# A change to a kernel

A Trainium2 kernel in raw Bass. Each change is traced through the code before it is run; then its result is given, and at the end why.

## The inputs

From the reference program:

~~~python
kernel_name = 'mk_flamingo_gated_d1_seqx_r2_308a24'
~~~

The reference program's inputs, by name, type and shape:

~~~text
x: float32 [4, 1024, 512]
ctx_768: float32 [4, 2048, 384]
g_xattn: float32 [1]
g_ffn: float32 [1]
L0_xattn_Wq: float32 [512, 512]
L0_xattn_bq: float32 [512]
L0_xattn_Wk: float32 [384, 512]
L0_xattn_bk: float32 [512]
L0_xattn_Wv: float32 [384, 512]
L0_xattn_bv: float32 [512]
L0_xattn_Wo: float32 [512, 512]
L0_xattn_bo: float32 [512]
L0_ffn_ln_gamma: float32 [512]
L0_ffn_ln_beta: float32 [512]
L0_ffn_fc1_q: int32 [512, 2048]
L0_ffn_fc1_scales: float32 [4, 2048]
L0_ffn_fc1_bias: float32 [2048]
L0_ffn_fc2_q: int32 [2048, 512]
L0_ffn_fc2_scales: float32 [16, 512]
L0_ffn_fc2_bias: float32 [512]
~~~

## The kernel

This version passes the check below. Parts that the changes do not touch are left out, as marked.

~~~python
from contextlib import ExitStack
import concourse.bass as bass
from concourse import mybir
ALU = mybir.AluOpType
ACT = mybir.ActivationFunctionType
AX_X = mybir.AxisListType.X
F32 = mybir.dt.float32
F32R = mybir.dt.float32r
I32 = mybir.dt.int32
P = 128
BANK = 512
HEADS = 16
D = 32
# ... lines 14 to 17 left out
def need(eng, sem, value):
    if isinstance(value, int) and value <= 0:
        return
    eng.wait_ge(sem, value)
# ... lines 22 to 31 left out
    for base in range(first):
        for slot in range(unroll):
            step(base, slot)
    with eng.Fori(first, bodies - last) as base:
        for slot in range(unroll):
# ... lines 37 to 39 left out
class Core:
# ... lines 41 to 43 left out
    def sb(self, ctx, name, shape, dt=F32):
        return ctx.enter_context(self.nc.sbuf_tensor(name, shape, dt))
    def sem(self, ctx, name):
        return ctx.enter_context(self.nc.semaphore(name))
# ... lines 48 to 55 left out
def project_queries(k, A, x, wq, bq, qT_d):
    nc, ps = k.nc, k.ps
    B, SQ, C = x.shape
    KT = C // P
    CH = B * SQ // BANK
    PER = SQ // BANK
# ... lines 62 to 64 left out
    with ExitStack() as ctx:
        sb = lambda name, shape, dt=F32: k.sb(ctx, "pq_" + name, shape, dt)
        sem = lambda name: k.sem(ctx, "pq_" + name)
# ... lines 68 to 102 left out
        block = ctx.enter_context(nc.Block())
        @block.gpsimd
# ... lines 105 to 122 left out
        @block.sync
# ... lines 124 to 145 left out
        @block.tensor
# ... lines 147 to 172 left out
        @block.scalar
# ... lines 174 to 195 left out
        @block.vector
# ... lines 197 to 242 left out
def project_keys_values(k, A, ctx_in, wk, bk, wv, bv, kT_d, v_d):
    nc, ps = k.nc, k.ps
    B, SK, CK = ctx_in.shape
# ... lines 246 to 248 left out
    PER = SK // BANK
    TT = BANK // P
    OUT = MT + TT
    rows = ctx_in.rearrange("b (t p) c -> (b t) p c", p=P)
    with ExitStack() as ctx:
        sb = lambda name, shape, dt=F32: k.sb(ctx, "kv_" + name, shape, dt)
        sem = lambda name: k.sem(ctx, "kv_" + name)
# ... lines 256 to 286 left out
        block = ctx.enter_context(nc.Block())
        @block.gpsimd
# ... lines 289 to 294 left out
        @block.sync
        def _(sp):
            def step(base, slot):
                par = slot % 2
                if (s := at(base, slot, 0, PER, CH)) is not None:
                    need(sp, c_turned, KT * (s - 1))
                    sp.dma_start(c_in[par][:, :, :], rows[bass.ds(TT * s, TT)].rearrange("t p c -> p t c")) \
# ... lines 302 to 323 left out
        @block.tensor
# ... lines 325 to 363 left out
        @block.scalar
# ... lines 365 to 371 left out
                if (c := at(base, slot, 1, 2, CH)) is not None:
                    par = (slot - 1) % 2
                    need(act, stored[par], 48 * (base + (slot - 1) // 2))
                    need(act, bound_done, 2 * MT * (c - 1))
                    if isinstance(c, int) and c == 0:
                        act.wait_ge(w_in, 64)
                    for m in range(MT):
                        need(act, kv_done, OUT * c + m + 1)
                        act.activation(k_hi[par][:, m, :], ps[:, 4 + m, :], ACT.Identity, bias=k_bias[:, m:m + 1]) \
                            .then_inc(khi_done, 1)
            run_steps(act, step, CH, 2, first=2, tail=1)
        @block.vector
        def _(dve):
            def prepare_weights():
                dve.wait_ge(w_in, 64)
                for i in range(2):
                    dve.tensor_copy(w_hi[i][:, :, :], w[i][:, :, :]).then_inc(setup, 1)
                for i in range(2):
                    dve.wait_ge(setup, i + 1)
                    dve.tensor_tensor(w_lo[i][:, :, :], w[i][:, :, :], w_hi[i][:, :, :].bitcast(F32),
                                      ALU.subtract).then_inc(setup, 1)
            def step(base, slot):
                if (s := at(base, slot, 0, 2, CH)) is not None:
                    need(dve, kv_done, OUT * (s - 1))
                    for kt in range(KT):
                        need(dve, chi_done, KT * s + kt + 1)
                        dve.tensor_tensor(cT_lo[slot][:, kt, :], ps[:, kt, :], cT_hi[slot][:, kt, :].bitcast(F32),
                                          ALU.subtract).then_inc(clo_done, 1)
                    if isinstance(s, int) and s == 0:
                        prepare_weights()
                if (c := at(base, slot, 1, 2, CH)) is not None:
                    par = (slot - 1) % 2
                    need(dve, stored[par], 48 * (base + (slot - 1) // 2))
                    for m in range(MT):
                        dve.wait_ge(khi_done, MT * c + m + 1)
                        hi = k_hi[par][:, m, :].bitcast(F32)
                        dve.scalar_tensor_tensor(k_lo[par][:, m, :], ps[:, 4 + m, :], k_bias[:, m:m + 1], hi,
                                                 ALU.add, ALU.subtract).then_inc(klo_done, 1)
                        need(dve, finite_done, MT * c + m)
                        dve.scalar_tensor_tensor(A["not_finite"][:, :], hi, 0.0, A["not_finite"][:, :], ALU.mult,
                                                 ALU.add).then_inc(finite_done, 1)
                    for t in range(TT):
                        dve.wait_ge(kv_done, OUT * c + MT + t + 1)
                        dve.tensor_tensor(v_out[par][:, :, D * t:D * (t + 1)],
                                          ps[:, 4 + t, :].rearrange("p (h d) -> p h d", d=D),
                                          v_bias[:, :].rearrange("p (h d) -> p h d", d=D), ALU.add) \
                            .then_inc(v_done, 1)
            run_steps(dve, step, CH, 2, first=2, tail=1)
            dve.wait_ge(finite_done, MT * CH)
            dve.wait_ge(bound_done, 2 * MT * CH)
            dve.tensor_reduce(ends[:, 0:1], A["q_sq_sum"][:, :], AX_X, ALU.max).then_inc(path, 1)
            dve.tensor_reduce(ends[:, 1:2], A["k_sq_sum"][:, :], AX_X, ALU.max).then_inc(path, 1)
            dve.tensor_reduce(ends[:, 3:4], A["not_finite"][:, :], AX_X, ALU.add).then_inc(path, 1)
            dve.memset(one_row[:, :], 1.0).then_inc(path, 1)
            dve.wait_ge(path, 4)
            dve.tensor_tensor(ends[:, 2:3], ends[:, 3:4], ends[:, 3:4], ALU.not_equal).then_inc(path, 1)
            dve.wait_ge(path_pe, 1)
            dve.tensor_reduce(found[:, 0:3], ps[0:1, 0, 0:3 * P].rearrange("p (i n) -> p i n", n=P), AX_X,
                              ALU.max).then_inc(path, 1)
            dve.wait_ge(path, 6)
            dve.tensor_tensor(pick[:, 0:1], found[:, 0:1], found[:, 1:2], ALU.mult).then_inc(path, 1)
            dve.wait_ge(path, 7)
            dve.tensor_scalar(pick[:, 1:2], pick[:, 0:1], (0.99 * CLAMP / D) ** 2, None, ALU.is_gt).then_inc(path, 1)
            dve.tensor_scalar(pick[:, 2:3], found[:, 2:3], -CLAMP, CLAMP, ALU.mult, ALU.add).then_inc(path, 1)
            dve.wait_ge(path, 9)
            dve.tensor_tensor(A["clip_path"][:, :], pick[:, 1:2], found[:, 2:3], ALU.max).then_inc(path, 1)
            dve.wait_ge(path_pe, 2)
            dve.tensor_copy(A["clip_high"][:, :], ps[:, 1, 0:1]).then_inc(path, 1)
            dve.wait_ge(path, 11)
            dve.tensor_scalar(A["clip_low"][:, :], A["clip_high"][:, :], -1.0, None, ALU.mult).then_inc(path, 1)
def attend(k, A, shape, qT_d, kT_d, v_d, oT_d, sum_d, inv_d, w1_raw, fc1_q, fc1_scales, w1_loaded):
    nc, ps = k.nc, k.ps
    B, SQ, SK = shape
    N_HEADS = B * HEADS
    HALVES = SQ // BANK
    QT = BANK // P
    PER_HEAD = HALVES * QT
    BUFS = 3
    UNROLL = BUFS * PER_HEAD
    BODY = UNROLL // QT
# ... lines 452 to 458 stand in the diff
    GP_ADDS = 5
    PARTS = 3 * D
    assert SK == 4 * BANK and HALVES == 2 and KVT == 16
    assert BODY * KVT % RING == 0
    def key_bank(lane, kv):
        return 4 + (KVT * lane + kv) % RING
    def unit_at(base, slot, lag):
        if at(base, slot, lag, UNROLL, STEPS) is None:
            return None, None, None
        return BODY * base + (slot - lag) // QT, (slot - lag) // QT % BODY, (slot - lag) % QT
    with ExitStack() as ctx:
        sb = lambda name, shape, dt=F32: k.sb(ctx, "at_" + name, shape, dt)
        sem = lambda name: k.sem(ctx, "at_" + name)
        k_stack = [sb(f"k_stack{i}", [P, SK], F32R) for i in range(BUFS)]
        q_stack = [sb(f"q_stack{i}", [P, SQ], F32R) for i in range(BUFS)]
        v_head = [sb(f"v_head{i}", [P, KVT, D]) for i in range(BUFS)]
        probT = [sb(f"probT{i}", [P, KVT, BANK]) for i in range(2)]
        gp_sum = [sb(f"gp_sum{i}", [P, 2, BANK]) for i in range(2)]
        half_max = sb("half_max", [P, BODY * QT, 2])
        row_max = sb("row_max", [P, QT])
        neg_pair = sb("neg_pair", [P, QT, 2])
        neg_lo = sb("neg_lo", [P, QT, 1])
        neg = sb("neg", [P, D], F32R)
        turned = [sb(f"turned{i}", [P, D]) for i in range(HALVES)]
        partial = sb("partial", [P, BANK])
        result = [sb(f"result{i}", [P, BANK]) for i in range(2)]
        ident_r = sb("ident_r", [P, P], F32R)
        ones = sb("ones", [P, D])
        ones_wide = sb("ones_wide", [P, BANK])
        clipped = sb("clipped", [P, 2 * BANK])
        wide = sb("wide", [P, 2, QT, P], F32R)
        neg_rows = [sb(f"neg_rows{i}", [P, BANK]) for i in range(2)]
        shifted = [sb(f"shifted{i}", [P, BANK]) for i in range(2)]
        const = sem("const")
        qk_loaded = [sem(f"qk_loaded{i}") for i in range(BUFS)]
        v_loaded = [sem(f"v_loaded{i}") for i in range(BUFS)]
# ... lines 495 to 501 stand in the diff
        clip_done = sem("clip_done")
        shift_done = sem("shift_done")
        exp_done = sem("exp_done")
        gp_added = sem("gp_added")
        pv_done = sem("pv_done")
        partial_done = sem("partial_done")
        partial_read = sem("partial_read")
        fold_done = sem("fold_done")
        gather_done = sem("gather_done")
        stored = [sem(f"stored{i}") for i in range(2)]
        sums_in = sem("sums_in")
        inverted = sem("inverted")
        block = ctx.enter_context(nc.Block())
        EARLY = N_HEADS - HEADS
        early_sums = [t[0:EARLY * HALVES, :] for t in (clipped[:, 0:BANK], clipped[:, BANK:2 * BANK], ones_wide)]
        def by_path(eng, steps):
            clipping = eng.value_load(A["clip_path"][0:1, 0:1], min_val=0, max_val=1)
            with eng.If(clipping > 0):
                steps(eng, True)
            with eng.Else():
                steps(eng, False)
        @block.gpsimd
        def _(pool):
            def step(base, lane):
                unit = BODY * base + lane
                if isinstance(unit, int) and unit >= UNITS:
                    return
                pairs = probT[lane % 2]
                need(pool, fold_done, unit - 1)
                pool.wait_ge(exp_done, KVT * unit + 4)
                pool.tensor_tensor(gp_sum[lane % 2][:, :, :], pairs[:, 0:2, :], pairs[:, 2:4, :], ALU.add) \
                    .then_inc(gp_added, 1)
                for i in range(1, GP_ADDS):
                    pool.wait_ge(exp_done, KVT * unit + 2 * i + 4)
                    pool.wait_ge(gp_added, GP_ADDS * unit + i)
                    pool.tensor_tensor(gp_sum[lane % 2][:, :, :], gp_sum[lane % 2][:, :, :],
                                       pairs[:, 2 * i + 2:2 * i + 4, :], ALU.add).then_inc(gp_added, 1)
            pool.memset(ones[:, :], 1.0).then_inc(const, 1)
            pool.memset(ones_wide[:, :], 1.0).then_inc(const, 1)
            run_steps(pool, step, UNITS, BODY, first=1)
        @block.sync
        def _(sp):
            def lay_out_maxima(head, slot, half):
                unit = HALVES * head + half
                sp.wait_ge(split_done, SPLITS * (unit + 1))
                rows = q_stack[slot][PARTS:PARTS + 2, BANK * half:BANK * (half + 1)].bitcast(F32) \
# ... lines 548 to 554 stand in the diff
                    r = bass.ds(D * n, D)
                    for g in range(3):
                        rows = slice(D * g, D * (g + 1))
                        sp.dma_start(q_stack[slot][rows, :].bitcast(F32), qT_d[g // 2][r, :]) \
                            .then_inc(qk_loaded[slot], 16)
                        sp.dma_start(k_stack[slot][rows, :].bitcast(F32), kT_d[g % 2][r, :]) \
                            .then_inc(qk_loaded[slot], 16)
                    need(sp, pv_done, HALVES * (n - BUFS + 1))
                    sp.dma_start(v_head[slot][:, :, :].rearrange("p t d -> p (t d)"),
                                 v_d[bass.ds(n, 1)].rearrange("h p n -> (h p) n")).then_inc(v_loaded[slot], 16)
                if (n := at(base, slot, 2, BUFS, N_HEADS)) is not None:
                    lay_out_maxima(n, (slot - 2) % BUFS, 1)
                if (n := at(base, slot, BUFS, BUFS, N_HEADS)) is not None:
                    last = isinstance(n, int) and n == N_HEADS - 1
                    for half in range(HALVES):
                        if last and half == 0:
                            load_early_sums()
                        if last and half == 1:
                            sp.wait_ge(inverted, 3)
                            sp.dma_start(inv_d[0:EARLY, :].rearrange("h (a n) -> (h a) n", n=BANK), early_sums[0]) \
                                .then_inc(sums_in, 16)
                        sp.wait_ge(gather_done, HALVES * n + half + 1)
                        cols = slice(BANK * half, BANK * (half + 1))
                        sp.dma_start(oT_d[bass.ds(D * n, D), cols], result[half][0:D, :]).then_inc(stored[half], 16)
                        for i in range(3):
                            sp.dma_start(sum_d[i][bass.ds(n, 1), cols], result[half][D * (i + 1):D * (i + 1) + 1, :]) \
                                .then_inc(stored[half], 16)
                if (n := at(base, slot, 1, BUFS, N_HEADS)) is not None:
                    lay_out_maxima(n, (slot - 1) % BUFS, 0)
            def load_early_sums():
                for half in range(HALVES):
                    sp.wait_ge(stored[half], 64 * EARLY)
                sp.wait_ge(const, 4 + 2 * BUFS)
                sp.wait_ge(max_done, 2 * STEPS)
                for i in range(3):
# ... lines 590 to 597 stand in the diff
            def scores(base, slot, n):
                s = at(base, slot, 0, UNROLL, STEPS)
                if s is None:
                    return
                buf = slot // PER_HEAD
                rows = slice(P * (slot % PER_HEAD), P * (slot % PER_HEAD + 1))
                if n == 0 and slot % PER_HEAD == 0:
                    pe.wait_ge(qk_loaded[buf], 96 * base + 96)
                if n % 2 == 0:
                    need(pe, max_done, 2 * (s - 1) + n // 2 + 1)
                mm = pe.matmul(ps[:, n, :], q_stack[buf][0:PARTS, rows],
                               k_stack[buf][0:PARTS, BANK * n:BANK * (n + 1)], start=True, stop=True)
                if n % 2:
                    mm.then_inc(score_done, 1)
            def keys(base, slot, i):
                unit, lane, r = unit_at(base, slot, KEYS)
                if unit is None:
                    return
# ... lines 616 to 622 stand in the diff
                q = BANK * (lane % HALVES)
                pe.matmul(ps[:, key_bank(lane, kv), :],
                          k_stack[buf][0:rows, P * kv:P * (kv + 1)], q_stack[buf][0:rows, q:q + BANK],
                          start=True, stop=True).then_inc(tile_done, 1)
            def spread_maxima(base, slot):
                unit, lane, r = unit_at(base, slot, TURN)
                if unit is None or r or not clipping:
                    return
                pe.wait_ge(split_done, SPLITS * (unit + 1))
                need(pe, gather_done, unit - 1)
                for t in range(QT):
                    cols = slice(P * t, P * (t + 1))
                    for part in range(2):
                        mm = pe.matmul(ps[:, 7, cols], wide[:, part, t, :], ident_r[:, :],
                                       start=(part == 0), stop=(part == 1))
                mm.then_inc(row_turned, 1)
            def values(base, slot, lag, rounds):
                unit, lane, r = unit_at(base, slot, lag)
                if unit is None or r:
                    return
                buf = lane // HALVES
                pe.wait_ge(exp_done, KVT * unit + 4 * rounds[-1] + 4)
                if rounds[0] == 0:
                    n_loads = (BODY * base + (slot - lag) // QT) // HALVES // BUFS if isinstance(base, int) else \
                        base + (slot - lag) // UNROLL
                    pe.wait_ge(v_loaded[buf], 16 * n_loads + 16)
                    need(pe, gather_done, unit)
                    if clipping and not (isinstance(unit, int) and unit + 1 >= UNITS):
                        pe.wait_ge(row_copied, unit + 2)
                for r in rounds:
                    for g in range(4):
                        mm = pe.matmul(ps[D * g:D * (g + 1), 7, :], v_head[buf][:, 4 * r + g, :],
                                       probT[lane % 2][:, 4 * r + g, :], start=(r == 0), stop=(r == QT - 1))
                if rounds[-1] == QT - 1:
                    mm.then_inc(pv_done, 1)
            def fold_values(base, slot):
                unit, lane, r = unit_at(base, slot, SUMS)
                if unit is None or r:
                    return
                pe.wait_ge(partial_done, unit + 1)
                pe.matmul(ps[0:D, 7, :], A["fold"][:, :], partial[:, :], start=True, stop=True)
                for g in range(1, 4):
                    mm = pe.matmul(ps[D * g:D * (g + 1), 7, :], ones[:, :], probT[lane % 2][:, KVT - 5 + g, :],
                                   start=True, stop=False)
                mm.then_inc(partial_read, 1)
            def last_sums(base, slot):
                unit, lane, r = unit_at(base, slot, FOLD)
                if unit is None or r:
                    return
                pe.wait_ge(gp_added, GP_ADDS * (unit + 1))
                for g, tile in ((1, probT[lane % 2][:, KVT - 1, :]), (2, gp_sum[lane % 2][:, 0, :]),
                                (3, gp_sum[lane % 2][:, 1, :])):
                    mm = pe.matmul(ps[D * g:D * (g + 1), 7, :], ones[:, :], tile, start=False, stop=True)
# ... lines 676 to 683 stand in the diff
                values(base, slot, PV[1], (2, 3))
# ... lines 685 to 692 stand in the diff
        def _(pe):
            pe.wait_ge(const, 4 + 2 * BUFS)
            by_path(pe, pe_steps)
        def act_steps(act, clipping):
            def exps(base, slot, i):
                unit, lane, r = unit_at(base, slot, KEYS)
                if unit is None:
                    return
                kv = 4 * r + i
                if kv == 0:
                    need(act, fold_done, unit - 1)
                    need(act, gp_added, GP_ADDS * (unit - 1))
                if clipping:
                    act.wait_ge(shift_done, KVT * unit + kv + 1)
                    src = shifted[kv % 2][:, :]
                else:
                    act.wait_ge(tile_done, KVT * unit + kv + 1)
                    src = ps[:, key_bank(lane, kv), :]
                act.activation(probT[lane % 2][:, kv, :], src, ACT.Exp).then_inc(exp_done, 1)
            def copy_maxima(base, slot):
                unit, lane, r = unit_at(base, slot, TURN)
                if unit is None or r or not clipping:
                    return
                act.wait_ge(row_turned, unit + 1)
                need(act, shift_done, KVT * (unit - 1))
                act.copy(neg_rows[lane % 2][:, :], ps[:, 7, :]).then_inc(row_copied, 1)
            def copy_partial(base, slot):
                unit, lane, r = unit_at(base, slot, PV[1])
                if unit is None or r:
                    return
                act.wait_ge(pv_done, unit + 1)
                need(act, partial_read, unit)
                act.copy(partial[:, :], ps[:, 7, :]).then_inc(partial_done, 1)
            def gather(base, slot):
                unit, lane, r = unit_at(base, slot, FOLD)
                if unit is None or r:
                    return
                act.wait_ge(fold_done, unit + 1)
                heads_before = (BODY * base + (slot - FOLD) // QT) // HALVES if isinstance(base, int) else \
                    BUFS * base + (slot - FOLD) // PER_HEAD
                need(act, stored[lane % 2], 64 * heads_before)
                act.copy(result[lane % 2][:, :], ps[:, 7, :]).then_inc(gather_done, 1)
            def step(base, slot):
                exps(base, slot, 0)
                exps(base, slot, 1)
                copy_partial(base, slot)
                copy_maxima(base, slot)
                gather(base, slot)
                exps(base, slot, 2)
                exps(base, slot, 3)
            run_steps(act, step, STEPS, UNROLL, first=1, tail=TAIL)
        @block.scalar
        def _(act):
            act.dma_start(w1_raw[1][:, :, :], fc1_q.rearrange("(k p) n -> p k n", p=P)).then_inc(w1_loaded, 16)
            act.dma_start(w1_raw[0][:, :], fc1_scales.rearrange("k n -> (k n)").partition_broadcast(P)) \
                .then_inc(w1_loaded, 16)
            by_path(act, act_steps)
        def dve_steps(dve, clipping):
            def maxima(slot, s, half):
                dve.wait_ge(score_done, 2 * s + half + 1)
                dst = half_max[:, slot, half:half + 1]
                src = ps[:, 2 * half:2 * half + 2, :].rearrange("p b n -> p (b n)")
                if clipping:
                    need(dve, max_done, 2 * s + half)
                    dve.tensor_scalar(clipped[:, :], src, A["clip_high"][:, 0:1], None, ALU.min, ALU.max,
                                      accum_out=dst).then_inc(max_done, 1)
                else:
                    dve.tensor_reduce(dst, src, AX_X, ALU.max).then_inc(max_done, 1)
            def split_maxima(base, slot):
                if slot % QT != QT - 1 or at(base, slot, 0, UNROLL, STEPS) is None:
                    return
                unit, first = BODY * base + slot // QT, slot - (QT - 1)
                n = SPLITS * unit
                half = slot // QT % HALVES
                pair = half_max[:, first:first + QT, :]
                dve.wait_ge(max_done, 2 * QT * (unit + 1))
                need(dve, split_done, n)
                if clipping:
                    dve.scalar_tensor_tensor(row_max[:, :], pair[:, :, 0], A["clip_low"][:, 0:1], pair[:, :, 1],
                                             ALU.max, ALU.max).then_inc(split_done, 1)
                    dve.wait_ge(split_done, n + 1)
                    need(dve, row_turned, unit)
                    dve.tensor_scalar(neg[:, 0:QT], row_max[:, :], -1.0, None, ALU.mult).then_inc(split_done, 1)
                    dve.wait_ge(split_done, n + 2)
                    dve.scalar_tensor_tensor(neg[:, QT:2 * QT], row_max[:, :], -1.0, neg[:, 0:QT].bitcast(F32),
                                             ALU.mult, ALU.subtract).then_inc(split_done, 1)
                    dve.wait_ge(split_done, n + 3)
                    for part in range(2):
                        dve.tensor_copy(wide[:, part, :, :], neg[:, QT * part:QT * (part + 1)].bitcast(F32).unsqueeze(2)
                                        .to_broadcast([P, QT, P])).then_inc(split_done, 1)
                else:
                    dve.tensor_reduce(neg_pair[:, :, 0], pair, AX_X, ALU.max, negate=True).then_inc(split_done, 1)
                    dve.tensor_reduce(neg_pair[:, :, 1].bitcast(F32R), pair, AX_X, ALU.max).then_inc(split_done, 1)
                    dve.tensor_reduce(neg[:, 0:QT], pair, AX_X, ALU.max, negate=True).then_inc(split_done, 1)
                    dve.wait_ge(split_done, n + 2)
                    dve.tensor_reduce(neg_lo[:, :, 0], neg_pair[:, :, :], AX_X, ALU.add).then_inc(split_done, 1)
# ... lines 789 to 795 stand in the diff
                if unit is None or not clipping:
                    return
                kv = 4 * r + i
                n = KVT * unit + kv
                dve.wait_ge(tile_done, n + 1)
                need(dve, exp_done, n - 1)
                dve.tensor_scalar(shifted[kv % 2][:, :], ps[:, key_bank(lane, kv), :],
                                  A["clip_high"][:, 0:1], A["clip_low"][:, 0:1], ALU.min, ALU.max) \
                    .then_inc(clip_done, 1)
                dve.wait_ge(clip_done, n + 1)
                dve.wait_ge(row_copied, unit + 1)
                dve.tensor_tensor(shifted[kv % 2][:, :], shifted[kv % 2][:, :], neg_rows[lane % 2][:, :],
                                  ALU.add).then_inc(shift_done, 1)
            def step(base, slot):
                s = at(base, slot, 0, UNROLL, STEPS)
                if s is not None:
                    maxima(slot, s, 0)
                shift(base, slot, 0)
                shift(base, slot, 1)
                if s is not None:
                    maxima(slot, s, 1)
                split_maxima(base, slot)
                shift(base, slot, 2)
                shift(base, slot, 3)
            run_steps(dve, step, STEPS, UNROLL, first=1, tail=TAIL if clipping else 0)
        @block.vector
        def _(dve):
            dve.tensor_copy(ident_r[:, :], A["ident"][:, :]).then_inc(const, 1)
            dve.memset(neg[:, :].bitcast(F32), 0.0).then_inc(const, 1)
            dve.wait_ge(const, 4)
            for stack in k_stack:
                for n in range(SK // BANK // 2):
                    dve.tensor_copy(stack[PARTS:PARTS + 2, 2 * BANK * n:2 * BANK * (n + 1)].rearrange(
                        "p (a n) -> p a n", a=2), ones_wide[PARTS:PARTS + 2, :].unsqueeze(1)
                        .to_broadcast([2, 2, BANK])).then_inc(const, 1)
            by_path(dve, dve_steps)
            dve.wait_ge(sums_in, 48)
            for i in range(1, 3):
                need(dve, inverted, i - 1)
                dve.tensor_tensor(early_sums[0], early_sums[0], early_sums[i], ALU.add).then_inc(inverted, 1)
            dve.wait_ge(inverted, 2)
            dve.reciprocal(early_sums[0], early_sums[0]).then_inc(inverted, 1)
def restore_weight(dve, temp, codes, scales, restored):
    dve.scalar_tensor_tensor(temp, codes, -ZERO_POINT, scales, ALU.add, ALU.mult).then_inc(restored, 1)
def second_norm_roots(act, A, small, tiles, end, root):
    act.wait_ge(end, 2)
    act.activation(small[:, 1, :], small[:, 0, :], ACT.Sqrt, bias=A["eps"][:, 0:1]).then_inc(root, 1)
    act.wait_ge(end, 5)
    act.activation(A["root2"][:, tiles], small[:, 4, :], ACT.Sqrt, bias=A["eps"][:, 0:1]).then_inc(root, 1)
def second_norm_coefs(dve, A, small, tiles, end, root):
    dve.tensor_copy(small[:, 0, :], A["mv_all"][:, tiles, 1]).then_inc(end, 1)
    dve.tensor_copy(A["mean1"][:, tiles], A["mv_all"][:, tiles, 0]).then_inc(end, 1)
    dve.wait_ge(root, 1)
    dve.reciprocal(small[:, 2, :], small[:, 1, :]).then_inc(end, 1)
    dve.wait_ge(end, 3)
    dve.tensor_tensor(small[:, 3, :], small[:, 0, :], small[:, 2, :], ALU.mult).then_inc(end, 1)
    dve.wait_ge(end, 4)
    dve.tensor_tensor(small[:, 4, :], small[:, 3, :], small[:, 2, :], ALU.mult).then_inc(end, 1)
    dve.wait_ge(root, 2)
    dve.reciprocal(small[:, 5, :], A["root2"][:, tiles]).then_inc(end, 1)
    dve.tensor_scalar(A["keep2"][:, tiles], A["root2"][:, tiles], A["tanhs"][:, 1:2], None, ALU.mult).then_inc(end, 1)
    dve.wait_ge(end, 6)
    dve.tensor_tensor(A["norm12"][:, tiles], small[:, 2, :], small[:, 5, :], ALU.mult).then_inc(end, 1)
def project_out(k, A, x, oT_d, sum_d, inv_d, wo, bo, g_attn, g_ffn, x1_d, x_keep, w1_raw, w1, w1_loaded, ff_in):
    nc, ps = k.nc, k.ps
    B, SQ, C = x.shape
    KT, TT = C // P, BANK // P
    CH = B * SQ // BANK
    STORED = CH - 2
    PER = SQ // BANK
    x_rows = x.rearrange("b (t p) c -> (b t) p c", p=P)
    gamma, beta, b1, b2 = ff_in
    with ExitStack() as ctx:
        sb = lambda name, shape, dt=F32: k.sb(ctx, "po_" + name, shape, dt)
        sem = lambda name: k.sem(ctx, "po_" + name)
        w_hi = sb("w_hi", [P, KT, C], F32R)
        w_lo = sb("w_lo", [P, KT, C], F32R)
        gates = sb("gates", [P, 2])
        bias_raw = sb("bias_raw", [2, C])
        bias_hi = sb("bias_hi", [2, C], F32R)
# ... lines 876 to 914 left out
        block = ctx.enter_context(nc.Block())
# ... lines 916 to 919 left out
        @block.gpsimd
# ... lines 921 to 927 left out
        @block.sync
        def _(sp):
            def load_outputs(s):
                batch, half, par = s // PER, s % PER, s % 2
                cols = slice(BANK * half, BANK * (half + 1))
# ... lines 933 to 979 left out
        @block.tensor
# ... lines 981 to 996 left out
        @block.scalar
# ... lines 998 to 1011 left out
        @block.vector
# ... lines 1013 to 1078 left out
def feed_forward(k, A, x1_d, x_in, raws, weights, fc2_q, fc2_scales, out):
# ... lines 1080 to 1092 left out
    with ExitStack() as ctx:
        sb = lambda name, shape, dt=F32: k.sb(ctx, "ff_" + name, shape, dt)
        sem = lambda name: k.sem(ctx, "ff_" + name)
# ... lines 1096 to 1129 left out
        block = ctx.enter_context(nc.Block())
        COEFS, NORM, TURN = 5, 6, 10
# ... lines 1132 to 1152 left out
        @block.sync
# ... lines 1154 to 1179 left out
        @block.tensor
        def _(pe):
            def step(base, slot):
                if (s := at(base, slot, 0, UNROLL, STEPS)) is not None:
# ... lines 1184 to 1197 left out
                    if TURN <= f < TURN + KT and (c := next_chunk(base, slot)) is not None:
                        turn(pe, c, f - TURN)
# ... lines 1200 to 1226 left out
        @block.scalar
        def _(act):
            def step(base, slot):
                if (s := at(base, slot, 0, UNROLL, STEPS)) is not None:
# ... lines 1231 to 1240 left out
                    if TURN <= f < TURN + KT and (c := next_chunk(base, slot)) is not None:
                        shape_h(act, c, f - TURN)
# ... lines 1243 to 1247 left out
        @block.gpsimd
# ... lines 1249 to 1255 left out
        @block.vector
        def _(dve):
# ... lines 1258 to 1291 left out
            def step(base, slot):
                if (s := at(base, slot, 0, UNROLL, STEPS)) is not None:
# ... lines 1294 to 1308 left out
                    if c is not None:
# ... lines 1310 to 1315 left out
                        if TURN <= f < TURN + KT:
                            split_h(par, c, f - TURN)
# ... lines 1318 to 1340 left out
def gated_cross_attention_block(nc, x, ctx_768, g_xattn, g_ffn, wq, bq, wk, bk, wv, bv, wo, bo,
                                ln_gamma, ln_beta, fc1_q, fc1_scales, fc1_bias, fc2_q, fc2_scales, fc2_bias, out):
    B, SQ, C = x.shape
# ... lines 1344 to 1399 left out
~~~

## The check

Each version is built for the chip and then run in the instruction-level simulator with its race detector on. The run must end, and the outputs must be finite and agree with the reference within bounds. A version can fail by a data race, a semaphore race, a deadlock, NaN or inf, wrong values, a read of memory that it has not written, or a refusal by the build. The simulator fills memory that was never written with NaN and refuses most reads of bytes that still belong to an earlier tile.

## Change 1, to the kernel above

~~~diff
--- before.py
+++ after.py
@@ -452,7 +452,7 @@
     STEPS = N_HEADS * PER_HEAD
     UNITS = N_HEADS * HALVES
     KVT = SK // P
-    TURN, KEYS, PV, SUMS, FOLD = 6, 7, (10, 11), 12, 13
+    TURN, KEYS, PV, SUMS, FOLD = 7, 8, (11, 12), 13, 14
     TAIL = FOLD + 1 - QT
     RING = 3
     SPLITS = 6
@@ -495,7 +495,7 @@
         score_done = sem("score_done")
         max_done = sem("max_done")
         split_done = sem("split_done")
-        row_loaded = sem("row_loaded")
+        row_loaded = [sem(f"row_loaded{i}") for i in range(HALVES)]
         row_turned = sem("row_turned")
         row_copied = sem("row_copied")
         tile_done = sem("tile_done")
@@ -548,7 +548,7 @@
                     .rearrange("w (t g r) -> w t g r", t=QT, g=P // D)
                 for g in range(P // D):
                     block = turned[half][D * g:D * g + 2 * QT, :]
-                    sp.dma_start(rows[:, :, g, :], block).then_inc(row_loaded, 16)
+                    sp.dma_start(rows[:, :, g, :], block).then_inc(row_loaded[half], 16)
             def step(base, slot):
                 if (n := at(base, slot, 0, BUFS, N_HEADS)) is not None:
                     need(sp, tile_done, HALVES * KVT * (n - BUFS + 1))
@@ -590,8 +590,8 @@
                     sp.dma_start(early_sums[i], sum_d[i][0:EARLY, :].rearrange("h (a n) -> (h a) n", n=BANK)) \
                         .then_inc(sums_in, 16)
             run_steps(sp, step, N_HEADS, BUFS, first=2, tail=BUFS)
-            sp.wait_ge(row_loaded, 64 * UNITS)
             for half in range(HALVES):
+                sp.wait_ge(row_loaded[half], 64 * N_HEADS)
                 sp.wait_ge(stored[half], 64 * N_HEADS)
             sp.wait_ge(sums_in, 64)
         def pe_steps(pe, clipping):
@@ -616,7 +616,7 @@
                 kv = 4 * r + i
                 buf, rows = lane // HALVES, PARTS if clipping else PARTS + 2
                 if kv == 0:
-                    pe.wait_ge(row_loaded, 64 * (unit + 1))
+                    pe.wait_ge(row_loaded[lane % HALVES], 64 * (BUFS * base + (slot - KEYS) // PER_HEAD + 1))
                     if clipping:
                         pe.wait_ge(row_copied, unit + 1)
                 need(pe, exp_done, KVT * unit + kv - RING + 1)
@@ -676,8 +676,8 @@
                 mm.then_inc(fold_done, 1)
             def step(base, slot):
                 scores(base, slot, 0)
+                scores(base, slot, 1)
                 keys(base, slot, 0)
-                scores(base, slot, 1)
                 keys(base, slot, 1)
                 spread_maxima(base, slot)
                 values(base, slot, PV[0], (0, 1))
@@ -685,8 +685,8 @@
                 fold_values(base, slot)
                 last_sums(base, slot)
                 scores(base, slot, 2)
+                scores(base, slot, 3)
                 keys(base, slot, 2)
-                scores(base, slot, 3)
                 keys(base, slot, 3)
             run_steps(pe, step, STEPS, UNROLL, first=1, tail=TAIL)
         @block.tensor
@@ -789,7 +789,7 @@
                     dve.wait_ge(split_done, n + 4)
                     dve.tensor_reduce(neg[:, QT:2 * QT], neg_lo[:, :, :], AX_X, ALU.max).then_inc(split_done, 1)
                 dve.wait_ge(split_done, n + 5)
-                need(dve, row_loaded, 64 * (unit - 1))
+                need(dve, row_loaded[half], 64 * (BUFS * base + slot // PER_HEAD))
                 dve.transpose(turned[half][:, :], neg[:, :].bitcast(F32)).then_inc(split_done, 1)
             def shift(base, slot, i):
                 unit, lane, r = unit_at(base, slot, KEYS)
~~~

### Trace

1. Hunks in order.
- Lags `TURN, KEYS, PV, SUMS, FOLD` each grow by one, and `TAIL` goes from 10 to 11.
- `row_loaded` becomes two semaphores.
- `lay_out_maxima` increments `row_loaded[half]`.
- The final SP wait is per half, 64 * N_HEADS.
- `keys` waits on `row_loaded[lane % HALVES]`.
- PE issues `scores(1)` before `keys(0)`, and `scores(3)` before `keys(2)`; this touches banks 0-3 and ring banks 4-6.
- The DVE wait before the write of `turned[half]` is per half.

2. Constants: PER_HEAD = 8, UNROLL = 24, BODY = 6, SPLITS = 6. The last FOLD action is for step STEPS-4 and falls at STEPS-4+14 = STEPS+10, so STEPS+11 steps are needed and TAIL = 11 supplies them. The last key step is STEPS+7. Every lag stays below 24, so one static first body still absorbs the negative indices. The body of `run_steps` is partly left out; the printed calls agree with it.

3. Do the counts fit? One (head, half) issues four DMAs of 16, which is 64. Keys at base 0, slot 8: head 0, half 0, wait 64. Slot 12: lane 1, wait 64 on semaphore 1. Slot 16: head 1, wait 128 on semaphore 0. Base 1, slot 0: (-8)//8 = -1, giving 3-1+1 = 3, wait 192; lane = (-2)%6 = 4, head 2, half 0. Base 5, slot 4: (-4)//8 = -1, head 14; lane = (-1)%6 = 5, half 1, wait 960. The last head waits 64*N_HEADS. These match.

4. The DVE wait is `64 * (BUFS * base + slot // PER_HEAD)`. Slots 3 and 7 give 0 and are skipped; slots 11 and 15 give 64 on semaphores 0 and 1. That is exactly the previous head's read of the same `turned[half]`. Could two groups of increments mix on one semaphore? SP issues head h+1's DMAs only after `split_done` of its transpose, and that transpose waits for 64*(h+1) on this semaphore. Groups never overlap, which respects the Trainium skill's DMA page warning about in-flight DMAs sharing a semaphore.

5. Does SP reach each layout in time? Half 0 of head n-1 follows the stores of head n-3, whose last gather (unit 2n-5) is at step 8n-6; the keys that need the layout are at 8n. Half 1 of head n-2 follows load n, which waits for tiles at step 8n-9 and `pv_done` at 8n-8; its keys are at 8n-4. The split of unit 2h+1 at 8h+7 needs the layout of head h-1 half 1, reachable after PE step 8h. No cycle there.

6. Gather of head h, half 0, at 8h+14 needs the store of h-1. That store follows a gather at 8h+10 and a layout whose split is at 8h+7. It closes.

7. The clipping path has the tightest new relation. Split u, at DVE step 4u+3, does `need(dve, row_turned, unit)`, and `spread_maxima` of u-1 is now at PE step 4u+3 as well. Is that a cycle? PE runs spread before `scores(2)` and `scores(3)`; DVE reaches the split only after `maxima(slot, s, 1)`, which needs `scores(3)`. Spread needs split u-1 (step 4u-1) and gather u-3 (step 4u+2). Neither depends on split u.

8. `values` of u-2 in that PE step waits for `row_copied` = u. ACT reaches that copy after exps 0 and 1, which need shifts 0 and 1; DVE performs those before maxima(1), and PE has already issued scores 0, 1 and keys 0, 1. So ACT proceeds without the split, then `values` and `scores(2)` follow.

9. Reordering: `scores(0)` waits 2(s-1)+1 and covers banks 0 and 1; `scores(2)` waits 2(s-1)+2 and covers banks 2 and 3. Their odd partners write only banks already released. `keys(0)` needs the exp three tiles back, slot i = 1 of the previous step; `keys(1)` needs i = 2, whose shift comes after that step's split, already satisfiable by step 7. `keys(2)` needs i = 3 of the previous step; `keys(3)` needs i = 0 of the same step, after `keys(0)`. Ring banks stay guarded.

10. Bank 7 order: TURN+4 = PV[0] still holds (7+4 = 11), and differences among TURN to FOLD are unchanged, so spread, copy, values, fold and gather interlock as their printed waits say. `probT` reuse keeps `fold_done` unit-1: fold of u-2 at 4u+6, exps at 4u+8. Stack reloads wait for `tile_done`; scores of that head precede its keys in PE order.

11. One extra semaphore is used; the total is left out. No new operand or memory appears. The riskiest access is the rewrite of `neg` and `wide` against the later transpose by PE; `need(dve, row_turned, unit)` orders it, and step 7 shows it can be met. The forecast is a clean run.

Verdict before the run: it passes the check (chance of passing: 92 in 100).

### Result

The version passed the check. It also gave the right result on a Trainium2 chip.

## Why change 1 passed

A near version deadlocked:

~~~text
DeadlockException: Deadlock detected!
simulate(): machine quiescent with 8 timeline(s) still parked — deadlock:
  Core 0: PE waits for SP, SP waits for PE.
  The program has branches, so an instruction said to be still to come may never run.
  Core 0: PE is stuck at I-17777 (FusedRegOps, just before kernel.py:624): at_row_loaded0 (Sem149) is 192 and must be >= 384. SP I-3363 (DMACopy, kernel.py:551) would add 16, but comes 13 instructions after I-3346, where SP is stuck; 27 more instructions would add to it.
[cut]
~~~

From that version to this one:

~~~diff
--- before.py
+++ after.py
@@ -617,5 +617,5 @@
                 buf, rows = lane // HALVES, PARTS if clipping else PARTS + 2
                 if kv == 0:
-                    pe.wait_ge(row_loaded[lane % HALVES], 64 * (BUFS * base + lane // HALVES + 1))
+                    pe.wait_ge(row_loaded[lane % HALVES], 64 * (BUFS * base + (slot - KEYS) // PER_HEAD + 1))
                     if clipping:
                         pe.wait_ge(row_copied, unit + 1)
~~~

The change moves `KEYS` to 8 = PER_HEAD and counts `row_loaded` per half, so the head number in the wait of `keys` must survive the lag. `unit_at` wraps `lane` modulo BODY = 6, while `base` is not lagged.

At base 1, slot 0, `unit` is 6 - 2 = 4 and `lane` is 4. The tile therefore belongs to head 2, half 0, which needs 3 × 64 = 192. The passing line gives `(slot - KEYS) // PER_HEAD` = -1, so 64 × (3 - 1 + 1) = 192.

The near version's `lane // HALVES` gives 2, so 64 × (3 + 2 + 1) = 384. The message shows exactly this: `at_row_loaded0` "is 192 and must be >= 384". 384 needs the maxima of heads 3 to 5, and the SP DMA that would add 16 comes after I-3346, where SP is stuck. SP is likely in a wait for PE's progress, such as `tile_done` or `pv_done` before a stack is reloaded; the message does not name that semaphore.

The deciding rule comes from the code: a wrapped lane cannot be added to an unlagged `base`. The mismatch is absent in body 0, where lanes of valid units have not wrapped.

The other tight place, split u against the spread of u-1 in one step, holds because `spread_maxima` precedes `scores(base, slot, 2)` in PE order.

The trace in hindsight. The forecast was right. Step 3 decided it: its trip at base 1, slot 0 gives 192, the very value that the near version missed. Its trip at base 5, slot 4 also recounts to 960.

Step 11 is false in "rewrite of `neg` and `wide` against the later transpose by PE": PE's matmul reads only `wide`, and `neg` is read by DVE, its rewrite held back by `need(dve, split_done, n)`. That step also ranks this access above the wrapped head count.

Step 6 is false in "That store follows a gather at 8h+10": the gather of head h, half 0, waits on `stored[0]`, and that store of head h-1 waits for the gather of its own half, at 4(2h-2)+14 = 8h+6; 8h+10 is the gather of half 1. The conclusion of the step stands. The other recounts of steps 5 to 10 agree with the lags. The pass settles their doubts about a cycle only for the branch of `by_path` that the simulated run took, which the result does not name, and the chip run gave the right result too. Step 2 rested on the left-out body of `run_steps`, and step 11 on an unprinted semaphore total.

To carry over. When a change lags a stage in an unrolled loop or splits its semaphore, evaluate each wait count at the first slots of the second body: an index wrapped modulo the body, added to the current `base`, counts one whole body too many.
